# A change to a kernel

A Trainium2 kernel in raw Bass for eight cores. Each change is traced through the code before it is run; then its result is given, and at the end why.

## The inputs

From the reference program:

~~~python
kernel_name = 'mk_adaln_d1_jaxref_1024_0f520a'
def setup_inputs(seed: int = 0):
    np.random.seed(seed)
    _w = jnp.asarray
    def _L0_attn_setup():
        import math
        import jax, jax.numpy as jnp
        import numpy as np
        NUM_BUCKETS = 32
        MAX_DISTANCE = 128
        HEADS = 16
        D_MODEL = 1024
        SEQ = 1024
        BATCH = 4
        SCALE = (D_MODEL // HEADS) ** (-0.5)
        def _rel_pos_bucket_causal(seq_len):
            pos = jnp.arange(seq_len)
            n = jnp.maximum(pos[:, None] - pos[None, :], 0)
            max_exact = NUM_BUCKETS // 2
            val_large = max_exact + (jnp.log(jnp.maximum(n, 1).astype(jnp.float32) / max_exact) / math.log(MAX_DISTANCE / max_exact) * (NUM_BUCKETS - max_exact)).astype(jnp.int32)
            val_large = jnp.minimum(val_large, NUM_BUCKETS - 1)
            return jnp.where(n < max_exact, n, val_large)
        key = jax.random.key(seed)
        ks = jax.random.split(key, 6)
        s = 0.02
        return {'x': jax.random.normal(ks[0], (BATCH, SEQ, D_MODEL), jnp.float32), 'Wq': jax.random.normal(ks[1], (D_MODEL, D_MODEL), jnp.float32) * s, 'bq': jnp.zeros((D_MODEL,), jnp.float32), 'Wk': jax.random.normal(ks[2], (D_MODEL, D_MODEL), jnp.float32) * s, 'bk': jnp.zeros((D_MODEL,), jnp.float32), 'Wv': jax.random.normal(ks[3], (D_MODEL, D_MODEL), jnp.float32) * s, 'bv': jnp.zeros((D_MODEL,), jnp.float32), 'Wo': jax.random.normal(ks[4], (D_MODEL, D_MODEL), jnp.float32) * s, 'bo': jnp.zeros((D_MODEL,), jnp.float32), 'rel_emb': jax.random.normal(ks[5], (NUM_BUCKETS, HEADS), jnp.float32) * s}
    _L0_attn_in = _L0_attn_setup()
    def _L0_ffn_setup():
        import jax, jax.numpy as jnp
        import numpy as np
        IN_F = 1024
        OUT_F = 1024
        B, S = (8, 4096)
        def _pack_ternary(tern):
            enc = (tern + 1.0).astype(jnp.int32).reshape(-1)
            return (enc[0::4] | enc[1::4] << 2 | enc[2::4] << 4 | enc[3::4] << 6).astype(jnp.int32)
        key = jax.random.key(seed)
        kx, kw = jax.random.split(key)
        x = jax.random.normal(kx, (B, S, IN_F), dtype=jnp.float32)
        w = jax.random.normal(kw, (OUT_F, IN_F), dtype=jnp.float32) * 0.02
        scale = jnp.maximum(jnp.mean(jnp.abs(w)), 1e-05)
        wn = w / scale
        tern = jnp.sign(wn) * (jnp.abs(wn) > 0.5).astype(jnp.float32)
        packed = _pack_ternary(tern)
        bias = jnp.zeros((OUT_F,), dtype=jnp.float32)
        return {'x': x, 'packed_weight': packed, 'weight_scale': scale.reshape(1), 'bias': bias}
    _L0_ffn_in = _L0_ffn_setup()
    _L0_c = _w((lambda *s: np.random.randn(*s).astype(np.float32) * 0.05)(8, 1024))
    _L0_wmod = _w((lambda *s: np.random.randn(*s).astype(np.float32) * 0.05)(1024, 6 * 1024) * (1024 ** -0.5))
    _d = {
        "L0_attn_x": _L0_attn_in["x"],
        "L0_attn_Wq": _L0_attn_in["Wq"],
        "L0_attn_bq": _L0_attn_in["bq"],
        "L0_attn_Wk": _L0_attn_in["Wk"],
        "L0_attn_bk": _L0_attn_in["bk"],
        "L0_attn_Wv": _L0_attn_in["Wv"],
        "L0_attn_bv": _L0_attn_in["bv"],
        "L0_attn_Wo": _L0_attn_in["Wo"],
        "L0_attn_bo": _L0_attn_in["bo"],
        "L0_attn_rel_emb": _L0_attn_in["rel_emb"],
        "L0_ffn_packed_weight": _L0_ffn_in["packed_weight"],
        "L0_ffn_weight_scale": _L0_ffn_in["weight_scale"],
        "L0_ffn_bias": _L0_ffn_in["bias"],
        "L0_c": _L0_c,
        "L0_wmod": _L0_wmod,
    }
    _x0 = _d["L0_attn_x"]
    _d["L0_attn_x"] = jax.random.normal(jax.random.fold_in(jax.random.key(seed), 1), (8, 2048, 1024), dtype=_x0.dtype)
    del _x0
    return _d
~~~

## The kernel

This version passes the check below. Parts that the changes do not touch are left out, as marked.

~~~python
import math
from contextlib import ExitStack
import ml_dtypes
import numpy as np
import concourse.bass as bass
import concourse.mybir as mybir
from concourse.ap import AP
from concourse.bass_utils import run_bass_kernel_spmd
F32 = mybir.dt.float32
F32R = mybir.dt.float32r
BF16 = mybir.dt.bfloat16
F16 = mybir.dt.float16
I32 = mybir.dt.int32
AF = mybir.ActivationFunctionType
ALU = mybir.AluOpType
AXX = mybir.AxisListType.X
SEQ = 2048
D = 1024
NH = 16
NT = SEQ // 128
NCH = D // 128
NP = NH // 2
NQC = SEQ // 512
EXPB = np.float32(-12.0)
F1 = np.float32(1.0)
F0 = np.float32(0.0)
ROUND = np.float32(1536.0)
INVERT = (4, 4, 6, 8)
MULTIPLY = (12, 14, 18, 24)
STEPS = [(qc, d, kt) for qc in range(NQC) for d in range(NP) for kt in range(4 * qc + 4)]
STEP_NO = {s: i for i, s in enumerate(STEPS)}
NEAR = [s for s in STEPS if s[2] - 4 * s[0] >= -1]
NEAR_NO = {s: i for i, s in enumerate(NEAR)}
PARTS = 4
# ... lines 35 to 53 stand in the diff
        end = parts.index(("part", ("O", t, 1), PARTS - 1))
        for kind, lag in BEHIND[qc + 1]:
            at.setdefault(end + lag, []).append((kind, t))
    return [x for n, part in enumerate(parts) for x in [part] + at.get(n, [])]
def _last_feed_forward(t):
    return [("O", t, 0), ("O", t, 1), ("SD",), ("O", t + 1, 0), ("RB",), ("O", t + 1, 1), ("O", t + 2, 0),
            ("OE", t, 0), ("OE", t, 1), ("O", t + 2, 1), ("OE", t + 1, 0), ("OE", t + 1, 1), ("Z2", t), ("H2", t), ("AM", t),
            ("O", t + 3, 0), ("OE", t + 2, 0), ("OE", t + 2, 1), ("Z2", t + 1), ("QZ", t), ("O", t + 3, 1),
            ("H2", t + 1), ("AM", t + 1), ("T2", t), ("Z2", t + 2), ("QZ", t + 1), ("B", t), ("OE", t + 3, 0), ("OE", t + 3, 1),
            ("F", t, 0), ("F", t, 1), ("H2", t + 2), ("AM", t + 2), ("T2", t + 1), ("Z2", t + 3), ("B", t + 1), ("QZ", t + 2),
            ("F", t + 1, 0), ("F", t + 1, 1), ("H2", t + 3), ("AM", t + 3), ("T2", t + 2), ("B", t + 2), ("QZ", t + 3),
            ("F", t + 2, 0), ("F", t + 2, 1), ("B", t + 3), ("T2", t + 3), ("F", t + 3, 0), ("F", t + 3, 1)]
def _columns(pr):
    return [("T1", pr, 0), ("T1", pr, 1)]
def _norms(pr):
    return [("Z1", 2 * pr), ("Z1", 2 * pr + 1)]
COST = {"T1": 0.6, "T2": 0.6}
def _parts(seq):
    out = []
    for item in seq:
        if item[0] in COST:
# ... lines 75 to 77 left out
        elif item[0] in PSUM_KINDS:
# ... lines 79 to 82 left out
def _spread(seq, qc, first_weight):
    slots = [s for s, step in enumerate(STEPS) if step[0] == qc and s % 2 == 0]
    weight = [first_weight if STEPS[s][2] == 0 else 1.0 for s in slots]
    todo = _parts(seq)
# ... lines 87 to 89 left out
    for s, wt in zip(slots, weight):
        upto += wt * total / sum(weight)
        while todo and done < upto - 0.5 * todo[0][1]:
            item, cost = todo[0]
            if item[0] == "part" and item[1][0] == "O" and s - slots[0] <= MULTIPLY[qc]:
# ... lines 95 to 99 left out
def _make_plan():
    before = [("L1", 0), ("L1", 1)] + _norms(0) + [("LB",), ("M1", 0), ("M1", 1), ("M1", 2), ("C1", 1), ("M1", 3)] + _columns(0)
    before += [("L1", 2), ("L1", 3)] + _norms(1) + [("C1", 3), ("M1", 4), ("M1", 5), ("M1", 6)] + _columns(1) + [("C1", 5), ("M1", 7), ("C1", 7)]
    before += [("K", 0, 0), ("Q", 0, 0)] + [("V", t, 0) for t in range(4)]
    k0, q0, k1, q1, k2, q2, k3, q3 = ([(which, qc, d) for d in range(NP)] for qc in range(NQC) for which in "KQ")
    v = [("V", t, half) for t in range(NT) for half in (0, 1)]
    mg = [("MG", g) for g in range(8)]
    seq = [k0[1], ("LE",), ("L1", 4), q0[1], ("L1", 5), k0[2], *_norms(2), q0[2], ("XL", 8), ("XL", 9), v[1], *_columns(2),
           ("L1", 6), k0[3], ("L1", 7), q0[3], *_norms(3), mg[0], v[3], v[5], *_columns(3), k0[4], q0[4],
           v[7], k1[0], mg[1], q1[0], k0[5], ("L1", 8), q0[5], ("L1", 9), k1[1], q1[1], *_norms(4), mg[2], k0[6],
           q0[6], ("XL", 10), k0[7], q0[7], ("XL", 11), *_columns(4), k1[2], mg[3], q1[2], ("L1", 10), k1[3], v[8],
           ("L1", 11), q1[3], v[9], *_norms(5), ("LW",), k1[4], mg[4], q1[4], v[10], ("XL", 12), v[11], k1[5],
           q1[5], *_columns(5), ("XL", 13), v[12], k1[6], mg[5], q1[6], v[13], v[14], k1[7], q1[7], v[15],
           ("WL", 2), ("WL", 3)]
    fill = _spread(seq, 0, 1.0)
    wof = [x for c in range(NCH) for x in (("WOF", c), ("WL", c + 4))]
    seq = [v[16], *wof[0:2], ("L1", 12), v[17], mg[6], *wof[2:4], ("L1", 13), v[18], *wof[4:6], v[19], *wof[6:8],
           v[20], *_norms(6), *wof[8:10], ("XL", 14), ("XL", 15), v[21], *wof[10:12], v[22], *wof[12:14], mg[7],
           *wof[14:16], ("BO",), v[23], ("PK", 4), k2[0], ("PK", 5), ("WB", 0), ("PK", 6), k2[1], ("WB", 1), ("PK", 7),
           k2[2], ("X2", 0), ("X2", 1), ("X2", 2), ("PK", 0), k2[3], ("FB",), ("PK", 1)]
    rest = _feed_forward(0, [k2[4:6], k2[6:8], q2[6:8]])
    rest = rest[:PARTS] + [("PK", 2)] + rest[PARTS:2 * PARTS] + [("PK", 3), ("ON",)] + rest[2 * PARTS:]
    cut = rest.index(("part", ("O", 3, 1), PARTS - 1)) + 1
    seq += rest[:cut] + q2[:6]
    fill |= _spread(seq, 1, 1.5)
    seq = rest[cut:-2 * PARTS] + _columns(6) + [("L1", 14), ("L1", 15)] + rest[-2 * PARTS:]
    seq += [v[24], *_norms(7), *v[25:27], *_columns(7), *v[27:32], k3[0]]
    seq += _feed_forward(1, [k3[1:3], k3[3:5], q3[0:2]]) + q3[2:3]
    fill |= _spread(seq, 2, 2.0)
    seq = [q3[3], k3[5], q3[4], k3[6], q3[5], k3[7]] + _feed_forward(2, [[], q3[6:7], q3[7:8]])
    fill |= _spread(seq, 3, 2.0)
    after = _last_feed_forward(12)
    return before, fill, after
BEFORE, FILL, AFTER = _make_plan()
def _make_order():
    order = []
    blocks, loads = [], []
    def put_out(item):
        order.append(("out", item))
        if item[0] == "O" and item[2] == 1:
            order.append(("R2", item[1]))
        if item[0] == "F" and item[2] == 1:
            order.append(("ST", item[1]))
            if item[1] + 3 < NT - 1:
                loads.append(("X2", item[1] + 3))
            if item[1] == 9:
                loads.append(("X2", NT - 1))
    for item in BEFORE:
        order.append(item)
        if item in (("C1", 3), ("C1", 7)):
            order.append(("out", ("M1", item[1])))
        elif item[0] in PSUM_KINDS and item[0] != "T1":
            put_out(item)
        if item == ("M1", 5):
# ... lines 154 to 162 left out
    for s in range(0, len(STEPS), 2):
        qc, _, kt = STEPS[s]
        order += [("EX", s), ("EM", s)]
        if kt == 0 and s:
            order += [("SU", s - 1), ("NM", s - 1)]
# ... lines 168 to 174 left out
        for item in FILL[s]:
# ... lines 176 to 182 left out
        order += [("QK", i) for i in (s + 2, s + 3) if i < len(STEPS)] + [("PV", s), ("PV", s + 1)]
# ... lines 184 to 187 left out
    end = len(STEPS) - 1
    order += [("SU", end), ("NM", end)]
    for item in AFTER:
        order.append(item)
        if item[0] == "OE":
            put_out(("O", *item[1:]))
        elif item[0] == "RB":
            order.append(("NX", end))
        elif item[0] in PSUM_KINDS and item[0] != "O":
# ... lines 197 to 200 left out
LAST_PV = ORDER.index(("PV", len(STEPS) - 1))
BEGIN = {i[1] if i[0] == "part" else i: n for n, i in enumerate(ORDER)
         if i[0] in PSUM_KINDS or i[0] == "part" and i[2] == 0}
GROUPS = list(BEGIN)
# ... lines 205 to 212 left out
NTH = {g: sum(1 for h in GROUPS[:n + 1] if h[0] == g[0]) for n, g in enumerate(GROUPS)}
# ... lines 214 to 216 left out
PAIRS_BEFORE = {s: sum(1 for c, d, kt in STEPS[:s] if kt == 4 * c + 3) for s in range(len(STEPS))}
def _oh_const():
# ... lines 219 to 225 left out
    scale = np.float32((D // NH) ** (-0.5))
# ... lines 227 to 229 left out
def build_nc():
    nc = bass.Bass("TRN2", target_bir_lowering=False)
    dt = nc.dram_tensor
    x_in = dt("x", [SEQ, D], F32, kind="ExternalInput")
    wqk_d = dt("wqk", [16, 128, D], F32, kind="ExternalInput")
    wv_d = dt("wv", [2, 128, NCH * 512], F32, kind="ExternalInput")
    wo_d = dt("wo", [D, D], F32, kind="ExternalInput")
    wma_d = dt("wma", [8, 128, NCH * 256], F32, kind="ExternalInput")
    wmb_d = dt("wmb", [32, 128, D], F32, kind="ExternalInput")
# ... lines 239 to 243 left out
    bor_d = dt("bor", [1, D], F32, kind="ExternalInput")
    fbr_d = dt("fbr", [1, D], F32, kind="ExternalInput")
# ... lines 246 to 249 left out
    eyeh_d = dt("eyeh", [128, 128], F16, kind="ExternalInput")
    out_d = dt("out", [SEQ, D], F32, kind="ExternalOutput")
# ... lines 252 to 255 left out
    def place(name, shape, dtp, offset):
        return nc.alloc_sbuf_tensor_at(name, shape, dtp, offset=offset)
    def sb(name, shape, dtp):
        size = {F32: 4, F32R: 4, I32: 4, BF16: 2, F16: 2}[dtp] * int(np.prod(shape[1:]))
        at = state["at"]
        state["at"] = at + -(-size // 32) * 32
        return place(name, shape, dtp, at), at
    with ExitStack() as ctx:
        sK, at_k = sb("sK", [128, NQC, NP, 512], BF16)
        sV, at_v = sb("sV", [128, NT, NH, 65], BF16)
        sQ0, at_q0 = sb("sQ0", [128, NP, 512], BF16)
        sQ1, _ = sb("sQ1", [128, NP, 512], BF16)
        sQ = [sQ0, sQ1]
        hT0, _ = sb("hT0", [128, NCH, 512], BF16)
        sz, _ = sb("sz", [128, 2, D], BF16)
        wv, _ = sb("wv_s", [128, 2, NCH, 512], BF16)
        wo, at_wo = sb("wo_s", [128, NCH, D], BF16)
        wf, at_wf = sb("wf_s", [128, NCH, D], BF16)
        wqk, at_wqk = sb("wqk_s", [128, 4, D], BF16)
        sE, _ = sb("sE", [128, NH, 240], BF16)
        sP, _ = sb("sP", [128, 4, 2, 512], BF16)
        sx, _ = sb("sx", [128, 2, D], F32)
# ... lines 278 to 284 stand in the diff
        rows4, at_rows = sb("rows", [128, 2, 512], F32)
        ssum = rows4[64:65, :, :]
        srow = rows4[0:1, :, :].rearrange("p a b -> p (a b)")
        cAr = place("cAr", [1, D], BF16, at_rows)
        sden, _ = sb("sden", [128, 8], F32)
        sinv, _ = sb("sinv", [128, 8], F32)
        srec, _ = sb("srec", [128, 8], BF16)
        srb, _ = sb("srb", [128, 2, 512], BF16)
        eye, _ = sb("eye_s", [128, 128], BF16)
        eyeh, _ = sb("eyeh_s", [128, 128], F16)
        sbqc, _ = sb("sbqc", [128, 8], F32)
        sbkc, _ = sb("sbkc", [128, 8], F32)
        sbvc, _ = sb("sbvc", [128, 8], F32)
        sccol, _ = sb("sccol", [128, 8], F32)
        ssil, _ = sb("ssil", [128, 8], F32)
        csil2, _ = sb("csil2", [128, 8, 2], F32R)
        a1c, _ = sb("a1c", [128, 16], F32)
        swsc, _ = sb("swsc", [128, 1], F32)
        pwr, _ = sb("pwr", [128, 1], F32)
        bv16, _ = sb("bv16", [128, 8], BF16)
        ones, _ = sb("ones", [1, 128], BF16)
        one2, _ = sb("one2", [1, 2], F32R)
        one2f, _ = sb("one2f", [1, 2], F32)
        st6, _ = sb("st6", [128, 2, 2, 6], F32)
        st2, _ = sb("st2", [128, 2, 2], F32)
        rstd, _ = sb("rstd", [128, 2], F32)
        snm, _ = sb("snm", [128, 2], F32)
        st6b, _ = sb("st6b", [128, 2, 2, 6], F32)
        st2b, _ = sb("st2b", [128, 2, 2], F32)
        rstdb, _ = sb("rstdb", [128, 2], F32)
        snmb, _ = sb("snmb", [128, 2], F32)
        sam, _ = sb("sam", [128, 2], F32)
        srm, _ = sb("srm", [128, 2], F32)
        srs, _ = sb("srs", [128, 2], F32)
        skap, _ = sb("skap", [128, 4], F32)
        wma_at = [at_wo, at_wo + 8192, at_wf, at_k + 8192, at_k + 16384, at_k + 24576, at_q0, at_q0 + 8192]
        wma = [place(f"wma{i}", [128, NCH, 256], F32R, at) for i, at in enumerate(wma_at)]
        hT1 = place("hT1", [128, NCH, 512], BF16, at_wf + 8192)
        at_v3 = at_v + 12 * NH * 65 * 2
        x_at = [at_x2, at_x2 + 4096, at_x2 + 8192, at_h2, at_v3, at_v3 + 4096]
        sx_first = [place(f"sx_first{i}", [128, D], F32, at) for i, at in enumerate(x_at)]
        ssr = place("ssr", [1, 2, 512], F32R, at_wqk)
        wst = place("wst", [128, 4, D], F32, at_wf)
        wblk = [wqk[:, n, :] for n in range(4)] + [wo[:, n, :] for n in range(8)]
        wmb_at = [at_k + 16384, at_k + 16384 + 4096, at_x2, at_x2 + 4096]
        wmb = [place(f"wmb{i}", [128, D], F32R, at) for i, at in enumerate(wmb_at)]
        fbr = place("fbr_s", [128, D], F32, at_h2)
        brow = place("brow", [1, D], F32, at_x2 + 8192)
        pk = place("pk_s", [128, NCH, 256], I32, at_k + 24576)
        csilb = place("csilb", [128, NCH, 128], F32R, at_q)
        srel = place("srel", [32, 16], F32R, at_r)
        soh = place("soh", [32, 128], F32R, at_r + 64)
        st5 = place("st5", [16, 128], F32, at_r + 576)
        stau = place("stau", [16, 384], F32, at_r + 1088)
        staub = place("staub", [16, 4, 384], BF16, at_r + 2624)
        gab = place("gab", [128, D], BF16, at_v3)
        gbb = place("gbb", [128, D], BF16, at_v3 + 2048)
        clm = place("clm", [128, 512], F32, at_v3 + 4096)
        cls = place("cls", [128, 512], F32, at_v3 + 6144)
        pku = place("pku", [128, 4, 256], I32, at_v3 + 4096)
# ... lines 345 to 349 left out
        def out_of(item, dtp=F32):
            b = BANK[item]
            n = 512 if dtp == F32 else 1024
            if b < 2:
                return p_f[b].bitcast(dtp)[:] if dtp != F32 else p_f[b][:]
            t = p_s[(b - 2) // 2]
            t = t.bitcast(dtp) if dtp != F32 else t
            return t[:, n * (b % 2):n * (b % 2) + n]
        def x1(t):
            return sx_first[t - 2][:] if 2 <= t < 8 else sx[:, t % 2, :]
        def xr(t):
            return x2[:, t % 3, :] if t < NT - 1 else sx[:, 0, :]
        def sem(name):
            return ctx.enter_context(nc.semaphore(name))
        l_ccol, l_bqc, l_bkc, l_bvc, l_wsc = (sem(n) for n in ("l_ccol", "l_bqc", "l_bkc", "l_bvc", "l_wsc"))
        l_rel, l_oh, l_eye, l_eyeh = (sem(n) for n in ("l_rel", "l_oh", "l_eye", "l_eyeh"))
        l_tau = [sem(f"l_tau{i}") for i in range(2)]
        l_E = [sem(f"l_E{i}") for i in range(2)]
        l_wv0, l_wv1, l_bo, l_fb, l_pk, l_out = (sem(n) for n in ("l_wv0", "l_wv1", "l_bo", "l_fb", "l_pk", "l_out"))
        l_xl = [sem(f"l_xl{i}") for i in range(8)]
        l_x2 = [sem(f"l_x2{i}") for i in range(4)]
        l_wma = [sem(f"l_wma{i}") for i in range(8)]
        l_wmb = [sem(f"l_wmb{i}") for i in range(4)]
        l_wqk = [sem(f"l_wqk{i}") for i in range(12)]
        l_den, l_rec = sem("l_den"), sem("l_rec")
        l_rb = [sem(f"l_rb{i}") for i in range(2)]
        l_wst = [sem(f"l_wst{i}") for i in range(8)]
# ... lines 377 to 382 stand in the diff
        a_k = sem("a_k")
        v_bn1, v_st1, g_r1, a_z1, a_ht = (sem(n) for n in ("v_bn1", "v_st1", "g_r1", "a_z1", "a_ht"))
        a_p, v_p, a_sum, v_num, v_rec, v_nrm = (sem(n) for n in ("a_p", "v_p", "a_sum", "v_num", "v_rec", "v_nrm"))
        v_mg, v_gat, v_wo, v_un, v_wf, v_bo, v_ca, v_cb, v_one = (
            sem(n) for n in ("v_mg", "v_gat", "v_wo", "v_un", "v_wf", "v_bo", "v_ca", "v_cb", "v_one"))
        v_o, v_bn2, v_st2, g_r2, a_z2, v_b = (
            sem(n) for n in ("v_o", "v_bn2", "v_st2", "g_r2", "a_z2", "v_b"))
        v_h, v_am, v_sc, a_q, v_qt, a_qt, v_y = (sem(n) for n in ("v_h", "v_am", "v_sc", "a_q", "v_qt", "a_qt", "v_y"))
        def hT(qc):
            return hT1 if qc == 1 else hT0
        def first_at(j):
            return (256 * j + 512 * (j // 4)) % 1024
        def rounded_wait(e, t):
            if t // 4 == 2:
                e.wait_ge(v_q16, t - 7)
            else:
                e.wait_ge(a_q, t + 1 - 4 * (t // 4 == 3))
        def keys_wait(e, qc, d):
            if qc < 3:
                e.wait_ge(a_k, NTH[("K", qc, d)])
            else:
                e.wait_ge(v_k, NTH[("K", qc, d)] - 3 * NP)
        def out_wait(e, g):
            if g[0] == "T1" and g in HT_BY_V:
                e.wait_ge(v_ht, 4 * (HT_BY_V.index(g) + 1))
            elif g[0] == "T1":
                e.wait_ge(a_ht, 4 * (HT_BY_A.index(g) + 1))
            elif g[0] == "K":
                keys_wait(e, *g[1:])
            elif g[0] == "Q":
                e.wait_ge(v_q, NTH[g])
            elif g[0] == "V":
                e.wait_ge(a_v, NTH[g])
            elif g[0] == "MG":
                e.wait_ge(v_mg, MG_READ[g[1]])
            elif g[0] == "WB":
                e.wait_ge(v_ca, NTH[g])
            elif g[0] == "SD":
# ... lines 421 to 430 stand in the diff
            e.wait_ge(v_ht, 4 * sum(1 for g in HT_BY_V if g[1] <= pr))
            e.wait_ge(a_ht, 4 * sum(1 for g in HT_BY_A if g[1] <= pr))
        def columns_free(e, qc):
            was = 0 if qc == 2 else 2
            e.wait_ge(t_k, max(NTH[("K", was, d)] for d in range(NP)))
            e.wait_ge(t_q, max(NTH[("Q", was, d)] for d in range(NP)))
            e.wait_ge(t_v, max(NTH[("V", 4 * was + 3, half)] for half in (0, 1)))
        def rows_wait(e, t):
            if t < NT - 1:
                e.wait_ge(l_x2[t % 3], 16 * (t // 3 + 1))
            else:
                e.wait_ge(l_x2[3], 16)
        def tensor(e):
            def bank(item, dtp=F32):
                if BANK[item] >= 2 and item[0] in ("O", "SD", "T2", "F"):
                    e.wait_ge(a_p, len(STEPS))
                if PREV[item] is not None:
                    out_wait(e, PREV[item])
                return out_of(item, dtp)
            e.wait_ge(l_rel, 16)
# ... lines 451 to 484 left out
            def keys_or_queries(which, qc, d, first, end):
# ... lines 486 to 491 left out
                pb = out_of(item)
# ... lines 493 to 497 left out
            def values(t, half, first, end):
# ... lines 499 to 503 left out
                pb = out_of(("V", t, half))
# ... lines 505 to 510 left out
            def rows(g, first, end):
# ... lines 512 to 514 left out
                pb = out_of(("MG", g))
# ... lines 516 to 523 left out
            def bias_row(half, first, end):
# ... lines 525 to 528 left out
                pb = out_of(("WB", half))
# ... lines 530 to 534 left out
            def scores(s):
                qc, d, kt = STEPS[s]
                qoff = max(0, 128 * kt - 512 * qc)
                if kt == 0:
                    e.wait_ge(v_q, NTH[("Q", qc, d)])
# ... lines 540 to 543 left out
                else:
                    for g in GROUPS:
                        if BANK[g] >= 2 and ORDER.index(g) < FIRST_QK:
                            out_wait(e, g)
# ... lines 548 to 553 left out
            def weighted(s):
                qc, d, kt = STEPS[s]
                qoff = max(0, 128 * kt - 512 * qc)
                if STEPS[s] in NEAR_NO:
                    e.wait_ge(v_p, NEAR_NO[STEPS[s]] + 1)
                else:
                    e.wait_ge(a_p, s + 1)
                e.wait_ge(a_v, NTH[("V", kt, d // 4)])
                if s == 0:
                    e.wait_ge(v_set, 1)
                if STEPS[s] == (3, 0, 12):
# ... lines 565 to 572 left out
            def projected(t, half, first, end):
                qc = t // 4
                if first == 0:
                    bank(("O", t, half))
# ... lines 577 to 580 left out
                pb = out_of(("O", t, half))
# ... lines 582 to 587 left out
                    m.then_inc(t_o, 1)
            def projected_end(t, half):
                if half == 0 and t == 12:
                    e.wait_ge(v_nrm, NP * NQC + 1)
                e.matmul(out_of(("O", t, half)), sQ[1][:, NCH - 1, 128 * (t % 4):128 * (t % 4 + 1)],
                         wo[:, NCH - 1, 512 * half:512 * (half + 1)], start=False, stop=True).then_inc(t_o, 1)
            def sums_by_rows():
                pb = bank(("SD",))
                e.wait_ge(a_sum, NP * NQC)
                e.wait_ge(v_set, 13)
                for i in range(8):
                    m = e.matmul(pb[:, 2 * i:2 * i + 2], ssr[0:1, i // 4, 128 * (i % 4):128 * (i % 4 + 1)], one2[:],
                                 start=True, stop=True)
                m.then_inc(t_sd, 1)
            def inverses_for_all():
                e.wait_ge(v_rec, 2 * NP * NQC)
                e.wait_ge(v_num, 2 * NP * NQC)
                for i in range(8):
                    m = e.matmul(p_o[:, 128 * i:128 * (i + 1)], srec[:, i:i + 1].to_broadcast([128, 128]), eye[:],
                                 start=True, stop=True)
                m.then_inc(t_rb, 1)
# ... lines 609 to 615 stand in the diff
                m.then_inc(t_t2, 1)
# ... lines 617 to 623 stand in the diff
                for c in range(first, end):
                    m = e.matmul(pb, qT[:, t % 2, 128 * c:128 * (c + 1)],
                                 wf[:, c, 512 * half:512 * (half + 1)], start=(c == 0), stop=(c == NCH - 1))
                if end == NCH:
                    m.then_inc(t_f, 1)
            def group(item, first=0, end=NCH):
                if item[0] == "K":
                    keys_or_queries(0, *item[1:], first, end)
                elif item[0] == "Q":
                    keys_or_queries(1, *item[1:], first, end)
                elif item[0] == "V":
                    values(*item[1:], first, end)
                elif item[0] == "MG":
                    rows(item[1], first, end)
                elif item[0] == "WB":
                    bias_row(item[1], first, end)
                elif item[0] == "O":
                    projected(*item[1:], first, end)
                elif item[0] == "F":
                    ternary(*item[1:], first, end)
            for item in ORDER:
# ... lines 645 to 662 left out
                elif item[0] == "T2":
                    transposed_integers(item[1])
                elif item[0] == "O":
# ... lines 666 to 668 left out
        def vector(e):
# ... lines 670 to 704 left out
            def out_transposes(pr, g):
                qc = pr // 2
                pb = out_of(("T1", pr, g), BF16)
                e.wait_ge(t_ht, NTH[("T1", pr, g)])
# ... lines 709 to 716 left out
            def out_keys(qc, d):
                e.wait_ge(t_k, NTH[("K", qc, d)])
# ... lines 719 to 721 left out
                e.tensor_scalar(sK[:, qc, d, :], out_of(("K", qc, d)),
                                sbkc[:, d:d + 1], None, ALU.add).then_inc(v_k, 1)
            def out_queries(qc, d):
                e.wait_ge(t_q, NTH[("Q", qc, d)])
# ... lines 726 to 729 left out
                e.tensor_scalar(sQ[qc % 2][:, d, :], out_of(("Q", qc, d)),
                                sbqc[:, d:d + 1], None, ALU.add).then_inc(v_q, 1)
            def out_rows(g):
                row, half = g // 2, g % 2
                pb = out_of(("MG", g))
# ... lines 735 to 769 left out
            def fold_gate(c):
                e.wait_ge(l_wst[c], 16)
                if c == 0:
                    e.wait_ge(v_gat, 2)
                    e.wait_ge(t_k, max(NTH[("K", 1, d)] for d in range(NP)))
                    e.wait_ge(t_q, max(NTH[("Q", 1, d)] for d in range(NP)))
# ... lines 776 to 786 left out
            def out_bias_row(half):
                e.wait_ge(t_wb, half + 1)
                e.wait_ge(v_bo, 1)
                e.tensor_add(cAr[:, 512 * half:512 * (half + 1)], out_of(("WB", half))[0:1, :],
# ... lines 791 to 795 left out
            def near(s):
                if STEPS[s] not in NEAR_NO:
                    return
                qc, d, kt = STEPS[s]
# ... lines 800 to 806 left out
            def numerators(s):
                qc, d, _ = STEPS[s]
# ... lines 809 to 820 left out
            def invert_last():
                n = NP * NQC - 1
                e.wait_ge(t_sd, 1)
                e.reciprocal(sinv[:], out_of(("SD",))[:, 0:16].rearrange("p (i o) -> p i o", o=2)[:, :, 0]).then_inc(v_rec, 1)
# ... lines 825 to 835 left out
            def normalise(s):
                qc, d, _ = STEPS[s]
# ... lines 838 to 841 left out
            def out_projected(t, half):
                cols = slice(512 * half, 512 * (half + 1))
                x = xr(t)[:, cols]
                e.wait_ge(t_o, NTH[("O", t, half)])
                rows_wait(e, t)
                e.tensor_add(x, x, out_of(("O", t, half))).then_inc(v_o, 1)
# ... lines 848 to 856 left out
                e.wait_ge(a_z2, t + 1)
                e.wait_ge(v_mg, MG_READ[7])
                e.tensor_mul(h2[:, b, :], h2[:, b, :], a2r[:]).then_inc(v_h, 1)
                e.wait_ge(v_h, 2 * t + 1)
                e.tensor_add(h2[:, b, :], h2[:, b, :], b2r[:]).then_inc(v_h, 1)
            def row_sizes(t):
                b = t % 2
                e.wait_ge(v_h, 2 * t + 2)
                e.tensor_reduce(sam[:, b:b + 1], h2[:, b, :], AXX, ALU.max,
                                apply_absolute_value=True).then_inc(v_am, 1)
                e.wait_ge(v_am, t + 1)
                if t >= 2:
                    rounded_wait(e, t - 2)
                e.tensor_scalar(srm[:, b:b + 1], sam[:, b:b + 1], 1e-5, 1.0 / 127.0,
                                ALU.max, ALU.mult).then_inc(v_sc, 1)
                e.wait_ge(v_sc, 3 * t + 1)
                e.reciprocal(srs[:, b:b + 1], srm[:, b:b + 1]).then_inc(v_sc, 1)
                if t == 0:
                    e.wait_ge(l_wsc, 16)
                if t >= 4:
                    e.wait_ge(v_y, 2 * (t - 3))
# ... lines 878 to 884 stand in the diff
                e.wait_ge(a_z2, t + 1)
                if t == 0:
# ... lines 887 to 896 stand in the diff
                e.wait_ge(t_f, NTH[("F", t, half)])
                e.wait_ge(v_b, t + 1)
                e.wait_ge(v_sc, 3 * t + 3)
                e.scalar_tensor_tensor(xr(t)[:, cols], out_of(("F", t, half)), skap[:, t % 4:t % 4 + 1], xr(t)[:, cols],
                                       ALU.mult, ALU.add).then_inc(v_y, 1)
            for item in ORDER:
                of = item[1] if item[0] == "out" else ("",)
                if item[0] == "L1":
                    stats1(item[1])
                elif item[0] == "EM":
                    near(item[1])
                elif item[0] == "NM":
                    numerators(item[1])
                elif item[0] == "NR":
                    invert(item[1])
                elif item == ("NX", len(STEPS) - 1):
                    normalise_last()
                elif item[0] == "NX":
                    normalise(item[1])
                elif item[0] == "PK":
                    unpack(item[1])
# ... lines 918 to 923 left out
                elif item[0] == "B":
                    add_bias(item[1])
                elif item[0] == "ON":
                    last_ones()
                elif item[0] == "H2":
                    second_norm(item[1])
                elif item[0] == "AM":
                    row_sizes(item[1])
                elif item[0] == "QZ" and item[1] // 4 == 2:
                    integers(item[1])
                elif of[0] == "M1":
                    out_columns(of[1])
                elif of[0] == "T1" and of in HT_BY_V:
                    out_transposes(*of[1:])
                elif of[0] == "K" and of[1] == 3:
                    out_keys(*of[1:])
                elif of[0] == "Q":
                    out_queries(*of[1:])
                elif of[0] == "MG":
                    out_rows(of[1])
                elif of[0] == "WB":
                    out_bias_row(of[1])
                elif of[0] == "SD":
# ... lines 947 to 954 stand in the diff
            e.wait_ge(l_ccol, 16)
            e.activation(ssil[:], sccol[:], AF.Silu, bias=F0, scale=F1).then_inc(a_sil, 1)
            e.wait_ge(v_set, 8)
            e.activation(stau[:], stau[:], AF.Exp, bias=F0, scale=F1).then_inc(a_tau, 1)
            def out_first_rows(j):
                e.wait_ge(t_m1, j + 1)
                at = first_at(j - 1)
                if j == 5:
                    e.wait_ge(t_c1, 2)
                e.activation(srow[:, 512 * (j // 2 % 2):512 * (j // 2 % 2) + 512], p_o[0:1, at:at + 512],
                             AF.Identity, bias=F0, scale=F1).then_inc(a_m1, 1)
            def exponentials(s):
                qc, d, kt = STEPS[s]
                qoff = max(0, 128 * kt - 512 * qc)
                e.wait_ge(t_s, s + 1)
                if s >= 4:
                    e.wait_ge(t_pv, s - 3)
                e.activation(sP[:, s % 4, :, qoff:512],
                             p_s[s % 2][:].rearrange("p (h j) -> p h j", h=2)[:, :, qoff:512],
                             AF.Exp, bias=EXPB, scale=F1).then_inc(a_p, 1)
# ... lines 975 to 984 left out
            def rows1(t):
                e.wait_ge(g_r1, 3 * t + 3)
                if t >= 2:
                    e.wait_ge(t_ht, NTH[("T1", t // 2 - 1, 1)])
                e.activation(sz[:, t % 2, :], x1(t), AF.Identity, scale=rstd[:, t % 2:t % 2 + 1],
                             bias=snm[:, t % 2:t % 2 + 1]).then_inc(a_z1, 1)
            def out_transposes(pr):
                qc = pr // 2
                pb = out_of(("T1", pr, 1), BF16)
                e.wait_ge(t_ht, NTH[("T1", pr, 1)])
                if pr == 0:
                    e.wait_ge(v_m1, 4)
                if qc >= 2 and pr % 2 == 0:
                    columns_free(e, qc)
                for c in range(4, 8):
                    e.activation(hT(qc)[:, c, 256 * (pr % 2):256 * (pr % 2) + 256], pb[:, 256 * (c - 4):256 * (c - 3)],
                                 AF.Identity, scale=a1c[:, 8 + c:9 + c], bias=a1c[:, c:c + 1]).then_inc(a_ht, 1)
            def rows2(t):
                e.wait_ge(g_r2, 3 * t + 3)
                if t >= 2:
                    rounded_wait(e, t - 2)
                else:
                    e.wait_ge(v_cb, 1)
# ... lines 1008 to 1014 stand in the diff
                e.wait_ge(t_v, NTH[("V", t, half)])
                if t == 12 and half == 0:
                    e.wait_ge(v_one, 1)
                pb = out_of(("V", t, half)).rearrange("p (h c) -> p h c", c=64)
                e.activation(sV[:, t, 8 * half:8 * half + 8, 0:64], pb, AF.Identity, bias=F0, scale=F1).then_inc(a_v, 1)
            def out_keys(qc, d):
                e.wait_ge(t_k, NTH[("K", qc, d)])
                if d == 0:
                    e.wait_ge(l_bkc, 16)
                    if qc == 2:
                        e.wait_ge(t_mk, 32)
                e.activation(sK[:, qc, d, :], out_of(("K", qc, d)), AF.Identity, bias=sbkc[:, d:d + 1],
# ... lines 1027 to 1034 stand in the diff
                if item[0] == "EX":
                    exponentials(item[1])
                elif item[0] == "M1" and item[1] % 2 == 1:
                    out_first_rows(item[1])
                elif item[0] == "SU":
                    sums(item[1])
                elif item[0] == "QZ" and item[1] // 4 != 2:
                    integers(item[1])
                elif item[0] == "Z1":
                    rows1(item[1])
                elif item[0] == "Z2":
# ... lines 1046 to 1052 stand in the diff
                elif item[0] == "out" and item[1][0] == "K" and item[1][1] < 3:
                    out_keys(*item[1][1:])
        def gpsimd(e):
            def load_x(t):
                e.dma_start(out=x1(t), in_=x_in[128 * t:128 * (t + 1), :]).then_inc(l_xl[t % 8], 16)
            e.dma_start(out=srel[:], in_=rel_d[:]).then_inc(l_rel, 16)
            e.dma_start(out=soh[:], in_=oh_d[:]).then_inc(l_oh, 16)
            for j in range(8):
                e.dma_start(out=wma[j][:].rearrange("p c j -> p (c j)"), in_=wma_d[j]).then_inc(l_wma[j], 16)
                for t in {0: (0, 1), 4: (2, 3)}.get(j, ()):
                    load_x(t)
            def load_block(n):
                which, _, d = BLOCKS[n]
                if n == 4:
                    e.wait_ge(t_m1, 2)
                e.dma_start(out=wblk[BLOCK_AT[n]], in_=wqk_d[2 * d + which]).then_inc(l_wqk[BLOCK_AT[n]], 16)
            def load_table(i, heads):
                e.wait_ge(l_tau[i], 16)
                e.dma_start(out=sE[:, heads, :], in_=AP(dtau, 128 * 384 * heads.start + 127, [
                    [383, 128], [128 * 384, heads.stop - heads.start], [1, 240]])).then_inc(l_E[i], 16)
# ... lines 1073 to 1101 left out
            def next_block(which, qc, d):
                n = _blk(qc, d, which)
                after = [m for m in range(n + 1, len(BLOCKS)) if BLOCK_AT[m] == BLOCK_AT[n]][:1]
                for m in after:
                    e.wait_ge((t_k, t_q)[which], NTH[("KQ"[which], qc, d)])
# ... lines 1107 to 1115 left out
            for item in ORDER:
# ... lines 1117 to 1128 left out
                elif item[0] == "LW":
# ... lines 1130 to 1135 left out
                    e.dma_start(out=fbr[:], in_=AP(fbr_d, 0, [[0, 128], [1, D]])).then_inc(l_fb, 16)
# ... lines 1137 to 1146 left out
        def sync(e):
# ... lines 1148 to 1161 left out
            spread_table(1, slice(4, NH))
            e.dma_start(out=sbvc[:], in_=bvc_d[:]).then_inc(l_bvc, 16)
            e.dma_start(out=eyeh[:], in_=eyeh_d[:]).then_inc(l_eyeh, 16)
            e.dma_start(out=swsc[:], in_=AP(wsc_d, 0, [[0, 128], [1, 1]])).then_inc(l_wsc, 16)
            def sums_to_columns(s):
                n = PAIRS_BEFORE[s]
                e.wait_ge(a_sum, n + 1)
                if n:
                    e.wait_ge(v_rec, 2 * n - 1)
                e.dma_start(out=sden[:], in_=ssum.rearrange("o h j -> o (h j)")).then_inc(l_den, 16)
            def inverses_to_rows(s):
                n = PAIRS_BEFORE[s]
                e.wait_ge(v_rec, 2 * n + 2)
                if n >= 2:
                    e.wait_ge(l_rb[n % 2], 16 * (n // 2))
                e.dma_start(out=drec[n % 2].rearrange("h (p j) -> (h p) j", j=8), in_=srec[:]).then_inc(l_rec, 16)
            def inverses_to_all(s):
                n = PAIRS_BEFORE[s]
                e.wait_ge(l_rec, 16 * (n + 1))
                if n >= 2:
# ... lines 1182 to 1189 stand in the diff
                elif item[0] == "NB":
                    inverses_to_all(item[1])
                elif item[0] == "WL" and item[1] < NCH:
                    c = item[1]
                    if c < 4:
                        e.wait_ge(t_k, max(NTH[("K", 1, d)] for d in range(NP)))
                        e.wait_ge(t_q, max(NTH[("Q", 1, d)] for d in range(NP)))
                        e.wait_ge(t_v, max(NTH[("V", 7, half)] for half in (0, 1)))
                    else:
                        e.wait_ge(v_wo, c - 3)
                    e.dma_start(out=wst[:, c % 4, :], in_=wo_d[128 * c:128 * (c + 1), :]).then_inc(l_wst[c], 16)
                elif item[0] == "X2":
                    t = item[1]
                    if t < 2:
                        e.wait_ge(t_mk, 32)
                    elif t == 2:
                        e.wait_ge(v_ca, 2)
                    elif t < NT - 1:
                        e.wait_ge(l_out, 16 * (t - 2))
                    else:
                        e.wait_ge(a_z1, NT - 1)
# ... lines 1211 to 1228 left out
def kernel(L0_attn_x, L0_attn_Wq, L0_attn_bq, L0_attn_Wk, L0_attn_bk,
# ... lines 1230 to 1249 left out
    shared = {
        "wqk": wqk, "wv": wv, "wo": woT, "wma": wma, "wmb": wmb, "pk": pk,
        "bqc": column(L0_attn_bq), "bkc": column(L0_attn_bk), "bvc": column(L0_attn_bv),
        "bor": np.ascontiguousarray(f32(L0_attn_bo).reshape(1, D)),
        "fbr": np.ascontiguousarray(f32(L0_ffn_bias).reshape(1, D)),
# ... lines 1255 to 1262 left out
~~~

## The check

Each version is built for the chip and then run in the instruction-level simulator with its race detector on. The run must end, and the outputs must be finite and agree with the reference within bounds. A version can fail by a data race, a semaphore race, a deadlock, NaN or inf, wrong values, a read of memory that it has not written, or a refusal by the build. The simulator fills memory that was never written with NaN and refuses most reads of bytes that still belong to an earlier tile.

## Change 1, to the kernel above

~~~diff
--- before.py
+++ after.py
@@ -35,19 +35,16 @@
 PSUM_KINDS = ("T1", "K", "Q", "V", "O", "T2", "F", "MG", "WB", "SD")
 def _blk(qc, d, which):
     return BLOCK_NO[which, max(qc, 1), d]
-BEHIND = {1: (("Z2", 3), ("H2", 7), ("AM", 9), ("QZ", 12), ("B", 14), ("T2", 15)),
-          2: (("Z2", 3), ("H2", 6), ("AM", 8), ("QZ", 10), ("B", 12), ("T2", 13)),
-          3: (("Z2", 2), ("H2", 3), ("AM", 4), ("QZ", 5), ("B", 6), ("T2", 7))}
+BEHIND = {1: (("Z2", 3), ("H2", 7), ("AM", 9), ("QZ", 12), ("TD", 12), ("B", 14), ("TC", 19)),
+          2: (("Z2", 3), ("H2", 6), ("AM", 8), ("QZ", 9), ("TD", 9), ("B", 11), ("TC", 14)),
+          3: (("Z2", 2), ("H2", 3), ("AM", 4), ("QZ", 5), ("TD", 5), ("B", 6), ("TC", 9))}
 def _feed_forward(qc, between):
     t0, t1, t2, t3 = range(4 * qc, 4 * qc + 4)
     def two(kind, t):
         return [(kind, t, 0), (kind, t, 1)]
     b = [list(x) for x in between]
     groups = two("O", t0) + two("O", t1) + b[0]
-    if qc < 2:
-        groups += two("O", t2) + two("F", t0) + b[1] + two("F", t1) + two("O", t3) + two("F", t2) + b[2] + two("F", t3)
-    else:
-        groups += two("F", t0) + b[1] + two("O", t2) + two("F", t1) + b[2] + two("O", t3) + two("F", t2) + two("F", t3)
+    groups += two("O", t2) + two("F", t0) + b[1] + two("F", t1) + two("O", t3) + two("F", t2) + b[2] + two("F", t3)
     parts = [("part", g, i) for g in groups for i in range(PARTS)]
     at = {}
     for t in (t0, t1, t2, t3):
@@ -278,7 +275,8 @@
         x2, at_x2 = sb("x2", [128, 3, D], F32)
         h2, at_h2 = sb("h2", [128, 2, D], BF16)
         q16, at_q = sb("q16", [128, D], F16)
-        qT, _ = sb("qT", [128, 2, D], BF16)
+        qT, at_qt = sb("qT", [128, 2, D], BF16)
+        qTh = place("qTh", [128, 2, D], F16, at_qt)
         a2r, at_r = sb("a2r", [128, D], BF16)
         b2r, _ = sb("b2r", [128, D], BF16)
         cBr, _ = sb("cBr", [128, D], BF16)
@@ -377,6 +375,7 @@
         t_tau, t_m1, t_ht, t_k, t_q, t_v = (sem(n) for n in ("t_tau", "t_m1", "t_ht", "t_k", "t_q", "t_v"))
         t_wb, t_s, t_pv, t_o, t_t2, t_f = (sem(n) for n in ("t_wb", "t_s", "t_pv", "t_o", "t_t2", "t_f"))
         t_mk, t_sd, t_rb = sem("t_mk"), sem("t_sd"), sem("t_rb")
+        l_qt = sem("l_qt")
         t_c1, a_m1, v_q16 = sem("t_c1"), sem("a_m1"), sem("v_q16")
         v_set, a_sil, a_tau, v_m1, v_ht, v_k, v_q, a_v = (
             sem(n) for n in ("v_set", "a_sil", "a_tau", "v_m1", "v_ht", "v_k", "v_q", "a_v"))
@@ -421,10 +420,8 @@
                 e.wait_ge(v_rec, 2 * NP * NQC - 1)
             elif g[0] == "O":
                 e.wait_ge(v_o, NTH[g])
-            elif g[0] == "T2" and g[1] < 12:
-                e.wait_ge(v_qt, NTH[g])
             elif g[0] == "T2":
-                e.wait_ge(a_qt, NTH[g] - 12)
+                e.wait_ge(a_qt, NTH[g])
             elif g[0] == "F":
                 e.wait_ge(v_y, NTH[g])
         def columns_wait(e, pr):
@@ -609,7 +606,7 @@
             def transposed_integers(t):
                 pb = bank(("T2", t), F16)
                 rounded_wait(e, t)
-                if t == 0:
+                if t == 12:
                     e.wait_ge(l_eyeh, 16)
                 for c in range(NCH):
                     m = e.transpose(pb[:, 128 * c:128 * (c + 1)], q16[:, 128 * c:128 * (c + 1)], eyeh[:])
@@ -617,7 +614,10 @@
             def ternary(t, half, first, end):
                 if first == 0:
                     bank(("F", t, half))
-                    out_wait(e, ("T2", t))
+                    if t < 12:
+                        e.wait_ge(v_qt, t + 1)
+                    else:
+                        out_wait(e, ("T2", t))
                     if t == 0:
                         e.wait_ge(v_wf, 8)
                 pb = out_of(("F", t, half))
@@ -878,7 +878,7 @@
                 e.tensor_mul(skap[:, t % 4:t % 4 + 1], srm[:, b:b + 1], swsc[:]).then_inc(v_sc, 1)
             def integers(t):
                 e.wait_ge(v_sc, 3 * t + 2)
-                e.wait_ge(t_t2, t)
+                e.wait_ge(l_qt, 16 * t)
                 e.tensor_scalar(q16[:], h2[:, t % 2, :], srs[:, t % 2:t % 2 + 1], float(ROUND),
                                 ALU.mult, ALU.add).then_inc(v_q16, 1)
             def add_bias(t):
@@ -887,10 +887,8 @@
                     e.wait_ge(v_cb, 1)
                 e.tensor_add(xr(t), xr(t), cBr[:]).then_inc(v_b, 1)
             def out_integers(t):
-                e.wait_ge(t_t2, t + 1)
-                if t >= 2:
-                    e.wait_ge(t_f, 2 * (t - 1))
-                e.tensor_scalar(qT[:, t % 2, :], out_of(("T2", t), F16),
+                e.wait_ge(l_qt, 16 * (t + 1))
+                e.tensor_scalar(qT[:, t % 2, :], qTh[:, t % 2, :],
                                 float(ROUND), None, ALU.subtract).then_inc(v_qt, 1)
             def out_ternary(t, half):
                 cols = slice(512 * half, 512 * (half + 1))
@@ -947,8 +945,8 @@
                     invert_last()
                 elif of[0] == "O":
                     out_projected(*of[1:])
-                elif of[0] == "T2" and of[1] < 12:
-                    out_integers(of[1])
+                elif item[0] == "TC":
+                    out_integers(item[1])
                 elif of[0] == "F":
                     out_ternary(*of[1:])
         def scalar(e):
@@ -1008,7 +1006,7 @@
                 e.activation(h2[:, t % 2, :], xr(t), AF.Identity, scale=rstdb[:, t % 2:t % 2 + 1],
                              bias=snmb[:, t % 2:t % 2 + 1]).then_inc(a_z2, 1)
             def out_integers(t):
-                e.wait_ge(t_t2, t + 1)
+                e.wait_ge(t_t2, t - 11)
                 e.wait_ge(t_f, 2 * (t - 1))
                 e.activation(qT[:, t % 2, :], out_of(("T2", t), F16), AF.Identity, bias=-ROUND, scale=F1).then_inc(a_qt, 1)
             def out_values(t, half):
@@ -1027,8 +1025,10 @@
                              scale=F1).then_inc(a_k, 1)
             def integers(t):
                 e.wait_ge(v_sc, 3 * t + 2)
-                if t:
-                    e.wait_ge(t_t2, t)
+                if 0 < t <= 12:
+                    e.wait_ge(l_qt, 16 * t)
+                elif t:
+                    e.wait_ge(t_t2, t - 12)
                 e.activation(q16[:], h2[:, t % 2, :], AF.Identity, bias=ROUND,
                              scale=srs[:, t % 2:t % 2 + 1]).then_inc(a_q, 1)
             for item in ORDER:
@@ -1046,7 +1046,7 @@
                     rows2(item[1])
                 elif item[0] == "out" and item[1] in HT_BY_A:
                     out_transposes(item[1][1])
-                elif item[0] == "out" and item[1][0] == "T2" and item[1][1] >= 12:
+                elif item[0] == "out" and item[1][0] == "T2":
                     out_integers(item[1][1])
                 elif item[0] == "out" and item[1][0] == "V":
                     out_values(*item[1][1:])
@@ -1182,8 +1182,15 @@
                     e.wait_ge(v_nrm, n - 1)
                 e.dma_start(out=srb[:, n % 2, :],
                             in_=AP(drec, 1024 * (n % 2), [[512, 2], [0, 64], [1, 512]])).then_inc(l_rb[n % 2], 16)
+            def integers_to_columns(t):
+                rounded_wait(e, t)
+                if t >= 2:
+                    e.wait_ge(t_f, 2 * (t - 1))
+                e.dma_start_transpose(out=qTh[:, t % 2, :].rearrange("p (c r) -> p c r", r=128), in_=q16[:]).then_inc(l_qt, 16)
             for item in ORDER:
-                if item[0] == "SU" and item[1] < len(STEPS) - 1:
+                if item[0] == "TD":
+                    integers_to_columns(item[1])
+                elif item[0] == "SU" and item[1] < len(STEPS) - 1:
                     sums_to_columns(item[1])
                 elif item[0] == "NR":
                     inverses_to_rows(item[1])
~~~

### Trace

**Step 1. Hunks in order.**
- `BEHIND`: for t<12, `T2` becomes `TD` (DMA transpose) and `TC` (convert). `_feed_forward` uses one group order for every qc.
- `qTh`: an F16 name over `qT`, same shape and bytes.
- `l_qt`: new DMA semaphore.
- `out_wait` for `T2`: `a_qt >= NTH[g]`.
- `transposed_integers`: the `l_eyeh` wait moves to t==12.
- `ternary`: waits `v_qt >= t+1` for t<12.
- VectorE `integers`: waits `l_qt >= 16*t`. VectorE `out_integers`: waits `l_qt >= 16*(t+1)`, then `qTh` to `qT`, no `t_f` wait.
- VectorE dispatch on `TC`. ScalarE `out_integers` waits `t_t2 >= t-11`. ScalarE `integers` waits `l_qt` up to t=12, then `t_t2 >= t-12`. ScalarE dispatch drops the t>=12 test.
- sync gains `integers_to_columns`, dispatched on `TD`.

**Step 2. Renumbered counts.** `T2` now exists only for t=12..15, so `NTH` is 1..4. ScalarE `out_integers(12)` waits `t_t2>=1` and (15) waits 4. `integers(13)` waits 1, meaning transpose 12 is done. `integers(12)` waits `l_qt>=192`, twelve DMAs of 16. `a_qt` for t=12 is 1. All agree.

**Step 3. Is `q16` overwritten while the DMA reads it?** Writer t waits `l_qt >= 16*t`, so transposes 0..t-1 have all completed. Transpose t+1 cannot start before `rounded_wait(e, t+1)`, which needs the writer that waited for 16*(t+1). At most one transpose is therefore in flight, and increments of two do not mix. `rounded_wait` gives `a_q>=t+1` for t<8 and `v_q16>=t-7` for 8..11, matching the engines that round.

**Step 4. Is a slot of `qT` overwritten while in use?** TD(t) waits `t_f >= 2*(t-1)`. For t=2 that is 2, both halves of F(0); for t=11 it is 20, through F(9). F(t-2) itself waited for `v_qt >= t-1`, so the convert of that slot is covered too. ScalarE at t=12 waits `t_f>=22`, through F(10). The old VectorE `t_f` wait moved to sync, ahead of the DMA. This closes.

**Step 5. Operands.** The transpose is issued from sync (HWDGE), 2-byte, 128 partitions, SBUF destination, which is what the Trainium skill's DMA page requires. Only sync is seen to transpose by DMA, so there is one stream. The convert runs in place with F16 in and BF16 out, both 2 bytes, same access pattern. Integers up to 127 are exact in BF16. The Trainium skill does not say how the three-dimensional destination of `dma_start_transpose` is ordered; the natural reading gives column c*128+p at `[p, c, r]`, as before.

**Step 6. Does TD wait for work that its own place precedes?** For qc=2, TD(10) sits at O(10,1)+5 and needs `t_f>=18`, both halves of F(8), which lie at +1..+8. Sync stalls there, but F(8)'s remaining parts need only PE inputs already converted by TC(8). It looks like a delay. For qc=0, TD(2) is at +12 after F(0) at +1..+8, so it is satisfied.

**Step 7. Does every TC precede its F in `ORDER`?** `PARTS = 4`, so two groups are 8 parts, and `at` puts an item after the part of that index.
- qc=1, lag 14. t0: O(t1) 8, b0 8, O(t2) 8, F(t0) at +25. t3: F(t2) 8, b2 `q3[0:2]` 8, F(t3) at +17. TC at +14 is earlier.
- qc=2, lag 9. t0: b0 is empty, F(8) at +17. t3: F(10) 8, b2 `q3[7:8]` 4, F(11) at +13. TC at +9 is earlier.
- qc=0, lag 19. t0: F(0) at +25. t1: b0, O(2), F(0), b1, then F(1) at +33. t2: F(0), b1, F(1), O(3), then F(2) at +33. t3: F(2) fills +1..+8, `q2[6:8]` fills +9..+16, and F(3,0) begins at +17. TC(3) at +19 comes after F(3,0) part 2.

So in `ORDER` the tensor engine reaches F(3,0) part 0, with `e.wait_ge(v_qt, t + 1)` = 4, two parts before the vector engine's entry for the fourth `v_qt` increment. The old `T2` lag of 15 stayed ahead of +17.

**Step 8. Is that inversion harmless, since each engine has its own queue?** It would be if VectorE could reach TC(3) without PE work that follows F(3,0) part 0. The split of `rest` decides this: `seq = rest[cut:-2 * PARTS] + _columns(6) + [("L1", 14), ("L1", 15)] + rest[-2 * PARTS:]`.

Formerly the last 8 entries were exactly F(3)'s 8 parts. Now the tail has 9 entries: p0, p1, p2, TC(3), p3 of F(3,0), then four of F(3,1). The last 8 start at p1. The sequence becomes F(3,0) p0, T1(6,0), T1(6,1), L1 14, L1 15, p1, p2, TC(3), p3 and so on.

**Step 9. Follow it.** PE stops at F(3,0) p0 on `v_qt >= 4`, having 3. T1(6,0) and T1(6,1) stand behind it on PE. ScalarE's `out_transposes` handles only `("T1", pr, 1)`, so T1(6,0) is evacuated by VectorE, which waits `t_ht >= NTH[("T1", 6, 0)]`. If that eviction stands ahead of TC(3), VectorE waits for PE and PE waits for VectorE. The lines that place evictions inside `FILL` are left out; the usual place is right after the group, which is ahead of p1 and TC(3).

**Step 10. Does anything else close the same loop?** The pieces are spread over even steps. Any `EM` of a near step, or `NM` at kt==0, between p0 and TC(3) needs QK or PV that PE issues after p0. Also F(3,0) is left open with two T1 groups beginning inside it, and only banks 0 and 1 serve fill groups. If a T1 takes F(3,0)'s bank, its `out_wait` needs `v_y` from a group whose later parts come behind it on PE. Each would be a further cycle.

**Step 11. Weighing.** The semaphore counts, slot reuse and operand forms hold. The TC lag of 19 for qc=0 puts the convert of tile 3 behind the matmuls that need it and shifts the `-2 * PARTS` cut, so T1(6,*) falls between them. That wait cycle depends on program order, not timing. The expected failure is a deadlock around F(3,0). The remaining doubt lies in the unseen placement of evictions and the transpose's build rules.

Verdict before the run: it deadlocks (chance of passing: 10 in 100).

### Result

The version deadlocked.

~~~text
DeadlockException: Deadlock detected!
simulate(): machine quiescent with 5 timeline(s) still parked — deadlock:
  Core 0: ACT waits for PE, PE waits for DVE, DVE waits for ACT.
  Core 0: ACT is stuck at I-7059 (EventSemaphore, just before kernel.py:970): t_s (Sem174) is 106 and must be >= 107. PE I-2305 (Matmult, kernel.py:547) would add 1, but comes 5 instructions after I-2300, where PE is stuck; 213 more instructions would add to it.
  Core 0: PE is stuck at I-2300 (EventSemaphore, just before kernel.py:625): v_qt (Sem225) is 3 and must be >= 4. DVE I-5630 (TensorScalarPtr, kernel.py:891) would add 1, but comes 28 instructions after I-5602, where DVE is stuck; 8 more instructions would add to it.
  Core 0: DVE is stuck at I-5602 (EventSemaphore, just before kernel.py:805): a_p (Sem200) is 106 and must be >= 107. ACT I-7061 (Activation, kernel.py:970) would add 1, but comes 2 instructions after I-7059, where ACT is stuck; 213 more instructions would add to it.
  Core 0: SP is stuck at I-8474 (EventSemaphore, just before kernel.py:1171): a_sum (Sem202) is 16 and must be >= 17. ACT I-7078 (Activation, kernel.py:981) would add 1, but comes 19 instructions after I-7059, where ACT is stuck; 15 more instructions would add to it.
  Core 0: PL is stuck at I-8156 (EventSemaphore, just before kernel.py:1096): v_st1 (Sem196) is 14 and must be >= 15. DVE I-5622 (BNStatsAggregate, kernel.py:697) would add 1, but comes 20 instructions after I-5602, where DVE is stuck; 1 more instruction would add to it.
~~~

## Trying a fix

Steps 7 and 10 found it: PE waits in `ternary` for `v_qt` 4, ACT for `t_s` 107, and DVE for `a_p` 107 ahead of `TC`(3). Lag 19 must fall below the +17 of F(3,0); 16 also restores the `-2 * PARTS` cut.

~~~diff
--- before.py
+++ after.py
@@ -36,5 +36,5 @@
 def _blk(qc, d, which):
     return BLOCK_NO[which, max(qc, 1), d]
-BEHIND = {1: (("Z2", 3), ("H2", 7), ("AM", 9), ("QZ", 12), ("TD", 12), ("B", 14), ("TC", 19)),
+BEHIND = {1: (("Z2", 3), ("H2", 7), ("AM", 9), ("QZ", 12), ("TD", 12), ("B", 14), ("TC", 16)),
           2: (("Z2", 3), ("H2", 6), ("AM", 8), ("QZ", 9), ("TD", 9), ("B", 11), ("TC", 14)),
           3: (("Z2", 2), ("H2", 3), ("AM", 4), ("QZ", 5), ("TD", 5), ("B", 6), ("TC", 9))}
~~~

`TC`(3) now stands directly before F(3,0) part 0, and the last eight entries of `rest` are again exactly the parts of F(3), so the T1(6) groups precede them. The lags of the other qc already keep `TC` ahead of F. `TD`(10) still waits for F(8), which its place precedes, but the later `TC`(10) follows F(8). The remaining doubts are the element order of the DMA transpose, and left-out waits between SP and DVE. Chance of passing: 77 in 100.

The patched version deadlocked.

~~~text
DeadlockException: Deadlock detected!
simulate(): machine quiescent with 5 timeline(s) still parked — deadlock:
  Core 0: PE waits for DVE, DVE waits for PE.
  Core 0: PE is stuck at I-4421 (EventSemaphore, just before kernel.py:547): v_q (Sem192) is 31 and must be >= 32. DVE I-6297 (TensorScalarPtr, kernel.py:730) would add 1, but comes 6 instructions after I-6291, where DVE is stuck.
  Core 0: DVE is stuck at I-6291 (EventSemaphore, just before kernel.py:812): t_pv (Sem175) is 302 and must be >= 304. PE I-4432 (Matmult, kernel.py:567) would add 1, but comes 11 instructions after I-4421, where PE is stuck; 17 more instructions would add to it.
[cut]
~~~

### A second try, on top of the first

The first fault is gone: `t_pv` reaches 302. A second one that it hid now shows. `scores(304)` opens pair 7 of qc=3 and waits for `v_q` 32, the eviction of Q(3,7). DVE still stands at `t_pv` 304, likely in `numerators(303)`, six instructions earlier. QK(304) precedes PV(302) in `ORDER`. The common group order moved `q3[7:8]` from +37..+40 to +53..+56 behind O(8,1), parts 84 to 87 of 96. At likely equal costs, slots before step 304 hold 63 of 72 weights, about 84 parts. Q(3,7) must move forward; placing it with Q(3,6) at +25..+32 does so and keeps the common order. F(11) then starts at +9 behind O(11,1), so `TC` needs lag 8. The message is cut.

~~~diff
--- before.py
+++ after.py
@@ -38,5 +38,5 @@
 BEHIND = {1: (("Z2", 3), ("H2", 7), ("AM", 9), ("QZ", 12), ("TD", 12), ("B", 14), ("TC", 16)),
           2: (("Z2", 3), ("H2", 6), ("AM", 8), ("QZ", 9), ("TD", 9), ("B", 11), ("TC", 14)),
-          3: (("Z2", 2), ("H2", 3), ("AM", 4), ("QZ", 5), ("TD", 5), ("B", 6), ("TC", 9))}
+          3: (("Z2", 2), ("H2", 3), ("AM", 4), ("QZ", 5), ("TD", 5), ("B", 6), ("TC", 8))}
 def _feed_forward(qc, between):
     t0, t1, t2, t3 = range(4 * qc, 4 * qc + 4)
@@ -124,5 +124,5 @@
     seq += _feed_forward(1, [k3[1:3], k3[3:5], q3[0:2]]) + q3[2:3]
     fill |= _spread(seq, 2, 2.0)
-    seq = [q3[3], k3[5], q3[4], k3[6], q3[5], k3[7]] + _feed_forward(2, [[], q3[6:7], q3[7:8]])
+    seq = [q3[3], k3[5], q3[4], k3[6], q3[5], k3[7]] + _feed_forward(2, [[], q3[6:8], []])
     fill |= _spread(seq, 3, 2.0)
     after = _last_feed_forward(12)
~~~

Q(3,7) becomes parts 60 to 63, well before the slot of step 302. With lag 8, `TC`(11) stands directly before F(11,0), and `TC`(10) still follows the last part of F(8,1), on which `TD`(10) depends. The count of parts stays 96 and F(11) stays last. F(9), O(11) and F(10) move back by four parts, which leaves their own waits in order. Left-out block loads and the element order of the transpose remain as doubts. Chance of passing: 80 in 100.

The patched version passed the check.

The pass confirms that both wait cycles are gone in the simulator; the patched version was not run on a chip. It cures them and keeps the DMA transpose, the `TC` converts and the common group order. It gives up one part of distance before `TC` for tiles 8 to 11, and no run tested that lag alone. Equal part costs were a guess at left-out lines. The message's line 812 falls in the left-out body of `numerators`, and a count of 304 in `t_pv` fits step 303.

## Why change 1 failed

The rule, from the code and the messages: with in-order engine queues, a wait must not stand, in its own engine's queue, ahead of work on which the awaited increment depends, directly or through other engines. Before the change, the old `("T2", 15)` kept the conversion of tile 3 ahead of F(3,0) and left the last eight entries to F(3).

The second fault has its own rule. `_spread` places a list by its share of the work, so a new group order moves the groups that it reorders to other slots. The eviction of a projection must still stand, in the queue of the engine that evicts it, ahead of any work that waits for what TensorE issues after the first scores that read it. The old order for qc of 2 and above gave Q(3,7) that room.

The Trainium skill's page on debugging hangs lists unsatisfiable semaphore waits as a cause, so a chip would hang too (not run).

The trace in hindsight. The forecast was right. Step 7 decided it, with the convert of tile 3 behind its consumer, and step 8 found the shifted cut; both recount correctly. Step 9's VectorE eviction of T1(6,0) rested on left-out lines and is not the reported edge. Step 10 named the real one, the `EM` of a near step. Its shared-bank cycle stays a guess.

The trace checked `TC` against F under the common group order, but not the deadline of the `q3[7:8]` group that this order moves. The run after the first try showed that fault. It went past `TD`(10), which bears out step 6's reading of a delay. Step 5's doubt about the destination of `dma_start_transpose` is settled in the simulator only: the patched version keeps that line and agrees with the reference.

To carry over. When a producer in a lag-placed schedule gets a new lag, compare it with the first part of its consumer for every tile and table row, and check fixed-length slices such as `rest[-2 * PARTS:]` that assume what the tail contains. When the group order changes as well, recount the deadline of every other group in the list, such as a query projection before its first scores.
